# A change to a kernel

A Trainium2 kernel in raw Bass. Each change is traced through the code before it is run; then its result is given, and at the end why.

## The inputs

The reference program's inputs, by name, type and shape:

~~~text
x: float32 [4, 2048, 512]
ctx_768: float32 [4, 77, 384]
g_xattn: float32 [1]
g_ffn: float32 [1]
L0_xattn_Wq: float32 [512, 512]
L0_xattn_Wk: float32 [384, 512]
L0_xattn_Wv: float32 [384, 512]
L0_xattn_Wo: float32 [512, 512]
L0_xattn_bo: float32 [512]
L0_ffn_w_gate: float32 [2048, 512]
L0_ffn_w_up: float32 [2048, 512]
L0_ffn_w_down: float32 [512, 2048]
~~~

## The kernel

This version passes the check below. Parts that the changes do not touch are left out, as marked.

~~~python
from contextlib import ExitStack
import concourse.bass as bass
from concourse import mybir
ALU = mybir.AluOpType
ACT = mybir.ActivationFunctionType
AX = mybir.AxisListType.X
F32 = mybir.dt.float32
F32R = mybir.dt.float32r
BF16 = mybir.dt.bfloat16
I16 = mybir.dt.int16
P = 128
BATCH, SEQ, DIM = 4, 2048, 512
KEYS, CTX = 77, 384
HEADS, HEAD = 8, 64
INNER = HEADS * HEAD
FFN = 2048
TILES = BATCH * SEQ // P
TILES_PER_BATCH = SEQ // P
PAIRS = TILES // 2
BATCH_PAIRS = TILES_PER_BATCH // 2
DC = DIM // P
CC = CTX // P
HP = HEADS // 2
PAIR_KEYS = 2 * KEYS
ALL_KEYS = HEADS * KEYS
HALF_KEYS = ALL_KEYS // 2
KC = -(-ALL_KEYS // P)
LAST_ROWS = ALL_KEYS - (KC - 1) * P
# ... lines 29 to 31 left out
WEIGHT = DC * FFN
SCALE = float(HEAD) ** -0.5
EPS = 1e-5
QMAX = 127.0
ROUND = float(3 << 22)
# ... lines 37 to 39 left out
def gated_block(nc, x_tok, x_feat, ctx_t, wk, wv, wq_t, wo, bo, gates, wg_t, wu_t, wd_t, out, a_scr, v_scr):
    with ExitStack() as keep:
        def sb(name, shape, dt):
            return keep.enter_context(nc.sbuf_tensor(name, shape, dt))
        ident_f = sb("ident_f", [P, P], F32)
        ident_b = sb("ident_b", [P, P], BF16)
        neg_half = sb("neg_half", [P, 1], F32)
        w_gate = sb("w_gate", [P, DC, FFN], BF16)
        w_up = sb("w_up", [P, DC, FFN], BF16)
# ... lines 49 to 60 stand in the diff
        def sem(name):
            return ctx.enter_context(nc.semaphore(name))
        ctx_sb = sb("ctx_sb", [P, CC, BATCH * KEYS], F32)
        wk_sb = sb("wk_sb", [P, CC, INNER], F32)
        wv_sb = sb("wv_sb", [P, CC, INNER], F32)
        wq_sb = sb("wq_sb", [P, HP, DIM], F32)
        wo_sb = sb("wo_sb", [P, HP, DIM], F32)
        wq_sum = sb("wq_sum", [P, HP], F32)
        wq_mean = sb("wq_mean", [P, HP], F32)
# ... lines 70 to 86 stand in the diff
        gate_q = sb("gate_q", [P, 1], F32)
        up_q = sb("up_q", [P, 1], F32)
        gate_sq = sb("gate_sq", [P, 1], F32)
        down_q = sb("down_q", [P, 1], F32)
        k_ps = ctx.enter_context(nc.psum_tensor("k_ps", [P, 4, 512], F32))
# ... lines 92 to 150 stand in the diff
                nc.gpsimd.memset(k_pairs[:, :, :, :], 0.0).then_inc(zeros_ready, 1)
                nc.gpsimd.memset(v_pairs[:, :, :], 0.0).then_inc(zeros_ready, 1)
                nc.gpsimd.memset(neg_half[:, :], -0.5)
                nc.gpsimd.memset(ident_f[:, :], 0.0).then_inc(idents_zeroed, 1)
                nc.gpsimd.memset(ident_b[:, :], 0.0).then_inc(idents_zeroed, 1)
                pool.wait_ge(idents_zeroed, 2)
                for m in (ident_f, ident_b):
                    nc.gpsimd.affine_select(out=m[:, :], in_=m[:, :], compare_op=ALU.not_equal, fill=1.0, base=0,
# ... lines 159 to 206 stand in the diff
                act.wait_ge(k_done, 1)
                for q in range(HP):
                    for h in range(2):
                        rows = slice(HEAD * h, HEAD * (h + 1))
# ... lines 211 to 213 left out
                last.then_inc(k_taken, 1)
                act.wait_ge(v_done, 1)
                for q in range(HP):
                    last = nc.scalar.activation(v_t[:, q, :], v_ps[:, q, 0:BATCH * KEYS], ACT.Copy)
                last.then_inc(v_taken, 1)
                act.wait_ge(gates_spread, 1)
# ... lines 220 to 254 stand in the diff
                nc.vector.tensor_scalar(wq_mean[:, :], wq_sum[:, :], 1.0 / DIM, None, ALU.mult).then_inc(wq_meaned, 1)
                dve.wait_ge(wq_meaned, 1)
# ... lines 257 to 312 stand in the diff
                dve.wait_ge(units_step, 3)
                nc.vector.tensor_tensor(gate_sq[:, :], gate_q[:, :], gate_q[:, :], ALU.mult).then_inc(units_step, 1)
                dve.wait_ge(units_step, 4)
                nc.vector.tensor_tensor(hidden_unit[:, :], gate_sq[:, :], up_q[:, :], ALU.mult)
# ... lines 317 to 323 stand in the diff
    with ExitStack() as ctx:
        def sb(name, shape, dt):
            return ctx.enter_context(nc.sbuf_tensor(name, shape, dt))
# ... lines 327 to 333 stand in the diff
        v_sb = sb("v_sb", [P, 2, KC, DIM], F32R)
        probs = sb("probs", [P, PROBS], F32)
# ... lines 336 to 371 left out
        s_ps = ctx.enter_context(nc.psum_tensor("s_ps", [P, 2, 512], F32))
        gu_ps = ctx.enter_context(nc.psum_tensor("gu_ps", [P, 2, 2, 512], F32))
        o_ps = ctx.enter_context(nc.psum_tensor("o_ps", [P, 512], F32))
        y_ps = ctx.enter_context(nc.psum_tensor("y_ps", [P, 512], F32))
        scores = s_ps[:, :, 0:HALF_KEYS].rearrange("p s (h j) -> p s h j", j=KEYS)
        pt_ps = s_ps[:, :, :].rearrange("p s n -> p (s n)")
        ht_ps = [gu_ps[:, 0, n, :].bitcast(BF16) for n in range(2)]
# ... lines 379 to 391 stand in the diff
        pt_done, pt_high_done, pt_low_done = sem("pt_done"), sem("pt_high_done"), sem("pt_low_done")
        attn_done, x1_done = sem("attn_done"), sem("x1_done")
# ... lines 394 to 411 left out
        class Step:
            def __init__(self, eng, k, o, values=()):
                self.k, self.o, self.fixed = k, o, isinstance(k, int)
                self.held = {}
                if not self.fixed:
                    self.held = {c: 2 * k + (o + c) for c in values}
                    for value in self.held.values():
                        eng.compute_val(value)
            def count(self, c):
                return self.held[c] if c in self.held else 2 * self.k + (self.o + c)
            def before(self, d):
                return self.count(d)
            def through(self, d):
                return self.count(d + 1)
            def par(self, d):
                return (self.o + d) % 2
            def pair(self, d):
# ... lines 429 to 436 stand in the diff
        def wait(eng, s, value):
            if not isinstance(value, int) or value > 0:
                eng.wait_ge(s, value)
        def steps(eng, step, values):
            for t in (-1, 0, 1):
                step(Step(eng, t // 2, t % 2))
            with eng.Fori(1, PAIRS - 2) as k:
                for o in range(2):
# ... lines 445 to 505 stand in the diff
                for t in range(TILES - 4, TILES):
                    step(Step(sp, t // 2, t % 2))
                for n in range(2):
                    sp.wait_ge(y_stored[n], 16 * PAIRS)
            @block.gpsimd
            def _(pool):
                nc.gpsimd.memset(probs[:, ALL_KEYS:ALL_KEYS + 1], 1.0).then_inc(ones_placed, 1)
                def low_part(s, d):
# ... lines 514 to 519 stand in the diff
                def step(s):
                    if s.has(2):
                        root(var1_ready, s, 2, rstd1, var_eps1, rstd1_done)
                    if s.has(1):
                        root(var2_ready, s, 1, rstd2, var_eps2, rstd2_done)
                    if s.has(3):
                        low_part(s, 3)
                start = Step(pool, 0, 0)
# ... lines 528 to 540 stand in the diff
                    nc.scalar.activation(probs_used, probs_used, ACT.Exp, scale=rstd1[:, 0:1]).then_inc(exp_done, 1)
# ... lines 542 to 547 left out
                def probs_high(s, d):
                    wait(act, pt_done, s.through(d))
                    wait(act, attn_done, s.before(d))
                    nc.scalar.activation(pt_high[:, :], pt_ps[:, 0:PROBS], ACT.Copy).then_inc(pt_high_done, 1)
# ... lines 552 to 563 left out
                def step(s):
                    if s.has(0):
                        square_quarter(s, 0)
                        square_quarter(s, 1)
                    if s.has(1):
                        probs_high(s, 1)
                    if s.has(0):
                        square_quarter(s, 2)
                        square_quarter(s, 3)
                    if s.has(3):
                        high_part(s, 3)
                    if s.has(0):
                        mark_hidden(s)
                    if s.has(1):
                        mark_input(s, 1)
                    if s.has(2):
# ... lines 580 to 595 stand in the diff
                                    last = nc.tensor.matmul(s_ps[:, n, 0:HALF_KEYS], x_part[:, s.par(d), c, :],
                                                            a_sb[:, a, c, n * HALF_KEYS:(n + 1) * HALF_KEYS],
                                                            start=(c == 0 and x_part is xf_high and a == 0),
                                                            stop=(c == DC - 1 and x_part is xf_low))
                    if chunks[-1] == DC - 1:
                        last.then_inc(scores_done, 1)
                def transpose_probs(s, d):
                    wait(pe, probs_ready, s.through(d))
                    for c in range(KC):
                        cols = P if c < KC - 1 else LAST_ROWS + 1
                        last = nc.tensor.transpose(pt_ps[0:cols, P * c:P * (c + 1)], probs[:, P * c:P * c + cols], ident_f[:, :])
                    last.then_inc(pt_done, 1)
# ... lines 608 to 614 stand in the diff
                            last = nc.tensor.matmul(o_ps[:, :], pt[0:rows, P * c:P * (c + 1)], v_sb[0:rows, v, c, :],
                                                    start=(c == 0 and pt is pt_high and v == 0),
                                                    stop=(c == KC - 1 and pt is pt_low))
                    last.then_inc(attn_done, 1)
                def gate_up(s, n):
# ... lines 620 to 627 left out
                    last.then_inc(gu_done[n], 1)
# ... lines 629 to 648 left out
                def step(s):
# ... lines 650 to 668 left out
                    if s.has(1):
# ... lines 670 to 676 stand in the diff
                def aggregate(mean_var, stats, stats_done, s, d, aggr_done):
# ... lines 678 to 681 left out
                def input_stats(s, d):
# ... lines 683 to 685 left out
                    nc.vector.tensor_scalar(var_eps1[:, :], mean_var1[:, 1:2], EPS, None, ALU.add).then_inc(var1_ready, 1)
                def shift_scores(s, d):
                    wait(dve, scores_done, s.through(d))
# ... lines 689 to 769 left out
                def step(s):
# ... lines 771 to 795 left out
                    if s.has(1):
                        hidden_unit_scale(s, 1)
# ... lines 798 to 803 stand in the diff
def kernel(x, ctx_768, g_xattn, g_ffn, L0_xattn_Wq, L0_xattn_Wk, L0_xattn_Wv, L0_xattn_Wo, L0_xattn_bo,
# ... lines 805 to 812 left out
    arrays = {
        "x_tok": np.ascontiguousarray(tiles),
        "x_feat": np.ascontiguousarray(tiles.reshape(TILES, P, DC, P).transpose(0, 3, 2, 1)),
# ... lines 816 to 823 left out
        "wu_t": rows(np.asarray(L0_ffn_w_up).T).reshape(P, WEIGHT),
        "wd_t": rows(np.asarray(L0_ffn_w_down).T).reshape(P, WEIGHT),
    }
# ... lines 827 to 834 stand in the diff
~~~

## The check

Each version is built for the chip and then run in the instruction-level simulator with its race detector on. The run must end, and the outputs must be finite and agree with the reference within bounds. A version can fail by a data race, a semaphore race, a deadlock, NaN or inf, wrong values, a read of memory that it has not written, or a refusal by the build. The simulator fills memory that was never written with NaN and refuses most reads of bytes that still belong to an earlier tile.

## Change 1, to the kernel above

~~~diff
--- before.py
+++ after.py
@@ -49,12 +49,16 @@
         w_down = sb("w_down", [P, FC, DIM], BF16)
         hidden_unit = sb("hidden_unit", [P, 1], F32)
         down_unit = sb("down_unit", [P, 1], F32)
-        prepare(nc, ctx_t, wk, wv, wq_t, wo, bo, gates, wg_t, wu_t, wd_t, a_scr, v_scr, ident_f, ident_b,
-                neg_half, w_gate, w_up, w_down, hidden_unit, down_unit)
+        a_raw = sb("a_raw", [P, DC, ALL_KEYS], F32)
+        v_raw = sb("v_raw", [P, KC, DIM], F32)
+        xf_sb = sb("xf_sb", [P, 2, DC, P], F32)
+        xf_loaded = [keep.enter_context(nc.semaphore(f"xf_loaded{n}")) for n in range(2)]
+        prepare(nc, x_feat, ctx_t, wk, wv, wq_t, wo, bo, gates, wg_t, wu_t, wd_t, a_scr, v_scr, ident_f, ident_b,
+                neg_half, w_gate, w_up, w_down, hidden_unit, down_unit, a_raw, v_raw, xf_sb, xf_loaded)
         run_tiles(nc, x_tok, x_feat, out, a_scr, v_scr, ident_f, ident_b, neg_half, w_gate, w_up, w_down,
-                  hidden_unit, down_unit)
-def prepare(nc, ctx_t, wk, wv, wq_t, wo, bo, gates, wg_t, wu_t, wd_t, a_scr, v_scr, ident_f, ident_b,
-            neg_half, w_gate, w_up, w_down, hidden_unit, down_unit):
+                  hidden_unit, down_unit, a_raw, v_raw, xf_sb, xf_loaded)
+def prepare(nc, x_feat, ctx_t, wk, wv, wq_t, wo, bo, gates, wg_t, wu_t, wd_t, a_scr, v_scr, ident_f, ident_b,
+            neg_half, w_gate, w_up, w_down, hidden_unit, down_unit, a_raw, v_raw, xf_sb, xf_loaded):
     with ExitStack() as ctx:
         def sb(name, shape, dt):
             return ctx.enter_context(nc.sbuf_tensor(name, shape, dt))
@@ -70,17 +74,14 @@
         k_pairs = sb("k_pairs", [P, HP, BATCH, PAIR_KEYS], F32)
         v_t = sb("v_t", [P, HP, BATCH * KEYS], F32)
         v_pairs = sb("v_pairs", [P, HP, ALL_KEYS], F32)
-        a_split = sb("a_split", [P, 2, 2, ALL_KEYS], F32R)
-        v_split = sb("v_split", [P, 2, 2, DIM], F32R)
-        v_gated = sb("v_gated", [P, DIM], F32)
+        a_out = sb("a_out", [P, 2, ALL_KEYS], F32)
+        v_out = sb("v_out", [P, 2, DIM], F32)
         bo_sb = sb("bo_sb", [1, DIM], F32)
-        bo_gated = sb("bo_gated", [1, DIM], F32)
-        bo_split = sb("bo_split", [1, 2, DIM], F32R)
         ones = sb("ones", [P, P], F32)
         gate_row = sb("gate_row", [1, 2], F32)
         gate_tanh = sb("gate_tanh", [P, 2], F32)
         staged = sb("staged", [P, 2, WEIGHT], F32)
-        part_sums = sb("part_sums", [P, 3, 16], F32)
+        part_sums = sb("part_sums", [P, 3, WEIGHT // 512], F32)
         row_sums = sb("row_sums", [P, 3], F32)
         unit = sb("unit", [P, 3], F32)
         inv_unit = sb("inv_unit", [P, 3], F32)
@@ -92,59 +93,64 @@
         v_ps = ctx.enter_context(nc.psum_tensor("v_ps", [P, 4, 512], F32))
         misc_ps = v_ps[:, 3, :]
         V_RING = 3
-        kv_loaded, q_loaded, wo_loaded = sem("kv_loaded"), sem("q_loaded"), sem("wo_loaded")
+        PIECES = 4
+        PIECE = WEIGHT // PIECES
+        ctx_loaded, wk_loaded, wv_loaded = sem("ctx_loaded"), sem("wk_loaded"), sem("wv_loaded")
+        q_loaded, wo_loaded = sem("q_loaded"), sem("wo_loaded")
         gates_loaded, bo_loaded = sem("gates_loaded"), sem("bo_loaded")
-        weight_loaded = [sem(f"weight_loaded{m}") for m in range(3)]
+        weight_loaded = [[sem(f"weight_loaded{m}_{p}") for p in range(PIECES)] for m in range(3)]
         ones_ready, zeros_ready, idents_zeroed = sem("ones_ready"), sem("zeros_ready"), sem("idents_zeroed")
         idents_ready = sem("idents_ready")
         k_done, v_done = sem("k_done"), sem("v_done")
         k_taken, v_taken, v_placed = sem("k_taken"), sem("v_taken"), sem("v_placed")
         wq_summed, wq_meaned, wq_centred = sem("wq_summed"), sem("wq_meaned"), sem("wq_centred")
-        gates_spread, tanh_done = sem("gates_spread"), sem("tanh_done")
-        a_done, a_high, a_low = sem("a_done"), sem("a_high"), sem("a_low")
-        vo_done, vo_gated, vo_high, vo_low = sem("vo_done"), sem("vo_gated"), sem("vo_high"), sem("vo_low")
-        bo_scaled, bo_high, bo_low = sem("bo_scaled"), sem("bo_high"), sem("bo_low")
+        gates_spread, tanh_done, bo_scaled = sem("gates_spread"), sem("tanh_done"), sem("bo_scaled")
+        a_done, a_taken = sem("a_done"), sem("a_taken")
+        vo_done, vo_taken = sem("vo_done"), sem("vo_taken")
         a_stored = [sem(f"a_stored{s}") for s in range(2)]
         v_stored = [sem(f"v_stored{s}") for s in range(2)]
         bo_stored = sem("bo_stored")
-        parts_summed, rows_summed, total_done = sem("parts_summed"), sem("rows_summed"), sem("total_done")
-        unit_done, inv_done = sem("unit_done"), sem("inv_done")
-        weight_scaled, weight_clipped, weight_done = sem("weight_scaled"), sem("weight_clipped"), sem("weight_done")
+        rows_summed, total_done, unit_done, inv_done = sem("rows_summed"), sem("total_done"), sem("unit_done"), sem("inv_done")
+        parts_summed, weight_scaled = sem("parts_summed"), sem("weight_scaled")
+        weight_clipped, weight_done = sem("weight_clipped"), sem("weight_done")
         units_step = sem("units_step")
+        def chunk_rows(c):
+            return P if c < KC - 1 else LAST_ROWS
         def chunk_pairs(c):
-            rows = P if c < KC - 1 else LAST_ROWS
-            return rows, range(c * P // PAIR_KEYS, (c * P + rows - 1) // PAIR_KEYS + 1)
+            return range(c * P // PAIR_KEYS, (c * P + chunk_rows(c) - 1) // PAIR_KEYS + 1)
+        def piece(m, p):
+            return staged[:, m % 2, PIECE * p:PIECE * (p + 1)]
         with nc.Block() as block:
             @block.sync
             def _(sp):
-                sp.dma_start(ctx_sb[:, :, :], ctx_t).then_inc(kv_loaded, 16)
-                sp.dma_start(wk_sb[:, :, :], wk).then_inc(kv_loaded, 16)
-                sp.dma_start(wv_sb[:, :, :], wv).then_inc(kv_loaded, 16)
+                sp.dma_start(ctx_sb[:, :, :], ctx_t).then_inc(ctx_loaded, 16)
+                sp.dma_start(wk_sb[:, :, :], wk).then_inc(wk_loaded, 16)
+                sp.dma_start(wv_sb[:, :, :], wv).then_inc(wv_loaded, 16)
                 sp.dma_start(wq_sb[:, :, :], wq_t).then_inc(q_loaded, 16)
                 sp.dma_start(wo_sb[:, :, :], wo).then_inc(wo_loaded, 16)
-                sp.dma_start(staged[:, 0, :], wg_t).then_inc(weight_loaded[0], 16)
-                sp.dma_start(staged[:, 1, :], wu_t).then_inc(weight_loaded[1], 16)
-                for b in range(BATCH):
+                for m, w in enumerate((wg_t, wu_t)):
+                    for p in range(PIECES):
+                        sp.dma_start(piece(m, p), w[:, PIECE * p:PIECE * (p + 1)]).then_inc(weight_loaded[m][p], 16)
+                for n in range(2):
+                    sp.dma_start(xf_sb[:, n, :, :], x_feat[n]).then_inc(xf_loaded[n], 16)
+                sp.wait_ge(bo_scaled, 1)
+                sp.dma_start(v_raw[LAST_ROWS:LAST_ROWS + 1, KC - 1, :], bo_sb[:, :]).then_inc(bo_stored, 16)
+                for b in range(1, BATCH):
+                    sp.dma_start(v_scr[b, LAST_ROWS:LAST_ROWS + 1, KC - 1, :], bo_sb[:, :]).then_inc(bo_stored, 16)
+                for b in range(1, BATCH):
                     for c in range(DC):
                         n = b * DC + c
-                        sp.wait_ge(a_low, n + 1)
-                        sp.dma_start(a_scr[b, :, :, c, :], a_split[:, n % 2, :, :].bitcast(F32)).then_inc(a_stored[n % 2], 16)
+                        sp.wait_ge(a_taken, n + 1)
+                        sp.dma_start(a_scr[b, :, c, :], a_out[:, n % 2, :]).then_inc(a_stored[n % 2], 16)
                     for c in range(KC):
                         n = b * KC + c
-                        rows = P if c < KC - 1 else LAST_ROWS
-                        sp.wait_ge(vo_low, n + 1)
-                        sp.dma_start(v_scr[b, 0:rows, :, c, :],
-                                     v_split[0:rows, n % 2, :, :].bitcast(F32)).then_inc(v_stored[n % 2], 16)
-                sp.wait_ge(weight_done, 1)
-                sp.dma_start(staged[:, 0, :], wd_t).then_inc(weight_loaded[2], 16)
-                sp.wait_ge(bo_low, 1)
-                for b in range(BATCH):
-                    sp.dma_start(v_scr[b, LAST_ROWS:LAST_ROWS + 1, :, KC - 1, :],
-                                 bo_split[:, :, :].bitcast(F32)).then_inc(bo_stored, 16)
+                        rows = chunk_rows(c)
+                        sp.wait_ge(vo_taken, n + 1)
+                        sp.dma_start(v_scr[b, 0:rows, c, :], v_out[0:rows, n % 2, :]).then_inc(v_stored[n % 2], 16)
                 sp.wait_ge(bo_stored, 16 * BATCH)
                 for s in range(2):
-                    sp.wait_ge(a_stored[s], 16 * BATCH * DC // 2)
-                    sp.wait_ge(v_stored[s], 16 * BATCH * KC // 2)
+                    sp.wait_ge(a_stored[s], 16 * len(range(DC, BATCH * DC)[s::2]))
+                    sp.wait_ge(v_stored[(KC + s) % 2], 16 * len(range(KC, BATCH * KC)[s::2]))
             @block.gpsimd
             def _(pool):
                 nc.gpsimd.memset(ones[:, :], 1.0).then_inc(ones_ready, 1)
@@ -159,48 +165,91 @@
                                             pattern=[[-1, P]], channel_multiplier=1).then_inc(idents_ready, 1)
             @block.tensor
             def _(pe):
-                pe.wait_ge(kv_loaded, 48)
-                for ps, w, done in ((k_ps, wk_sb, k_done), (v_ps, wv_sb, v_done)):
+                def project(ps, w, done):
                     for q in range(HP):
                         for c in range(CC):
                             last = nc.tensor.matmul(ps[:, q, 0:BATCH * KEYS], w[:, c, P * q:P * (q + 1)], ctx_sb[:, c, :],
                                                     start=(c == 0), stop=(c == CC - 1))
                     last.then_inc(done, 1)
+                def fold_keys(b):
+                    for c in range(DC):
+                        n = b * DC + c
+                        if n >= 2:
+                            pe.wait_ge(a_taken, n - 1)
+                        for q in range(HP):
+                            half = 2 * (n % 2) + q // 2
+                            col = (q % 2) * PAIR_KEYS
+                            last = nc.tensor.matmul(k_ps[:, half, col:col + PAIR_KEYS], wq_sb[:, q, P * c:P * (c + 1)],
+                                                    k_pairs[:, q, b, :], start=True, stop=True)
+                        last.then_inc(a_done, 1)
+                def fold_values(b):
+                    pe.wait_ge(v_placed, b + 1)
+                    for c in range(KC):
+                        n = b * KC + c
+                        if n >= V_RING:
+                            pe.wait_ge(vo_taken, n - V_RING + 1)
+                        rows, pairs = chunk_rows(c), chunk_pairs(c)
+                        for q in pairs:
+                            last = nc.tensor.matmul(v_ps[0:rows, n % V_RING, :], v_pairs[:, q, P * c:P * c + rows],
+                                                    wo_sb[:, q, :], start=(q == pairs[0]), stop=(q == pairs[-1]))
+                        last.then_inc(vo_done, 1)
+                def total(m):
+                    pe.wait_ge(rows_summed, m + 1)
+                    nc.tensor.matmul(misc_ps[:, 4 + m:5 + m], ones[:, :], row_sums[:, m:m + 1],
+                                     start=True, stop=True).then_inc(total_done, 1)
+                pe.wait_ge(ctx_loaded, 16)
+                pe.wait_ge(wk_loaded, 16)
+                project(k_ps, wk_sb, k_done)
+                pe.wait_ge(wv_loaded, 16)
+                project(v_ps, wv_sb, v_done)
                 pe.wait_ge(ones_ready, 1)
                 pe.wait_ge(gates_loaded, 16)
                 pe.wait_ge(v_taken, 1)
                 nc.tensor.matmul(misc_ps[:, 0:2], ones[0:1, :], gate_row[0:1, :], start=True, stop=True).then_inc(gates_spread, 1)
                 pe.wait_ge(wq_centred, 1)
                 pe.wait_ge(k_taken, 1)
+                fold_keys(0)
                 pe.wait_ge(wo_loaded, 16)
-                for b in range(BATCH):
-                    for c in range(DC):
-                        n = b * DC + c
-                        if n >= 2:
-                            pe.wait_ge(a_low, n - 1)
-                        for q in range(HP):
-                            half = 2 * (n % 2) + q // 2
-                            col = (q % 2) * PAIR_KEYS
-                            last = nc.tensor.matmul(k_ps[:, half, col:col + PAIR_KEYS], wq_sb[:, q, P * c:P * (c + 1)],
-                                                    k_pairs[:, q, b, :], start=True, stop=True)
-                        last.then_inc(a_done, 1)
-                    pe.wait_ge(v_placed, b + 1)
-                    for c in range(KC):
-                        n = b * KC + c
-                        if n >= V_RING:
-                            pe.wait_ge(vo_gated, n - V_RING + 1)
-                        rows, pairs = chunk_pairs(c)
-                        for q in pairs:
-                            last = nc.tensor.matmul(v_ps[0:rows, n % V_RING, :], v_pairs[:, q, P * c:P * c + rows],
-                                                    wo_sb[:, q, :], start=(q == pairs[0]), stop=(q == pairs[-1]))
-                        last.then_inc(vo_done, 1)
                 pe.wait_ge(tanh_done, 1)
-                for m in range(3):
-                    pe.wait_ge(rows_summed, m + 1)
-                    nc.tensor.matmul(misc_ps[:, 4 + m:5 + m], ones[:, :], row_sums[:, m:m + 1],
-                                     start=True, stop=True).then_inc(total_done, 1)
+                fold_values(0)
+                total(0)
+                fold_keys(1)
+                fold_values(1)
+                total(1)
+                fold_keys(2)
+                fold_values(2)
+                fold_keys(3)
+                fold_values(3)
+                total(2)
             @block.scalar
             def _(act):
+                def take_keys(b, c):
+                    n = b * DC + c
+                    act.wait_ge(a_done, n + 1)
+                    if b == 0:
+                        there = a_raw[:, c, :]
+                    else:
+                        there = a_out[:, n % 2, :]
+                        if n >= DC + 2:
+                            act.wait_ge(a_stored[n % 2], 16 * ((n - DC) // 2))
+                    nc.scalar.activation(there.rearrange("p (s n) -> p s n", s=2),
+                                         k_ps[:, 2 * (n % 2):2 * (n % 2) + 2, 0:HALF_KEYS], ACT.Copy).then_inc(a_taken, 1)
+                def take_values(b, c):
+                    n = b * KC + c
+                    rows = chunk_rows(c)
+                    act.wait_ge(vo_done, n + 1)
+                    if b == 0:
+                        there = v_raw[0:rows, c, :]
+                    else:
+                        there = v_out[0:rows, n % 2, :]
+                        if n >= KC + 2:
+                            act.wait_ge(v_stored[n % 2], 16 * ((n - KC) // 2))
+                    nc.scalar.activation(there, v_ps[0:rows, n % V_RING, :], ACT.Copy,
+                                         scale=gate_tanh[0:rows, 0:1]).then_inc(vo_taken, 1)
+                def scale_weight(m, p):
+                    act.wait_ge(inv_done, m + 1)
+                    nc.scalar.activation(piece(m, p), piece(m, p), ACT.Copy,
+                                         scale=inv_unit[:, m:m + 1]).then_inc(weight_scaled, 1)
                 act.dma_start(gate_row[:, :], gates).then_inc(gates_loaded, 16)
                 act.dma_start(bo_sb[:, :], bo).then_inc(bo_loaded, 16)
                 act.wait_ge(zeros_ready, 2)
@@ -220,35 +269,64 @@
                 nc.scalar.activation(gate_tanh[:, :], misc_ps[:, 0:2], ACT.Tanh).then_inc(tanh_done, 1)
                 act.wait_ge(tanh_done, 1)
                 act.wait_ge(bo_loaded, 16)
-                nc.scalar.activation(bo_gated[:, :], bo_sb[:, :], ACT.Copy, scale=gate_tanh[0:1, 0:1]).then_inc(bo_scaled, 1)
-                act.wait_ge(bo_scaled, 1)
-                nc.scalar.activation(bo_split[:, 0, :], bo_gated[:, :], ACT.Copy).then_inc(bo_high, 1)
-                for b in range(BATCH):
-                    for c in range(DC):
-                        n = b * DC + c
-                        act.wait_ge(a_done, n + 1)
-                        if n >= 2:
-                            act.wait_ge(a_stored[n % 2], 16 * (n // 2))
-                        nc.scalar.activation(a_split[:, n % 2, 0, :].rearrange("p (s n) -> p s n", s=2),
-                                             k_ps[:, 2 * (n % 2):2 * (n % 2) + 2, 0:HALF_KEYS], ACT.Copy).then_inc(a_high, 1)
+                nc.scalar.activation(bo_sb[:, :], bo_sb[:, :], ACT.Copy, scale=gate_tanh[0:1, 0:1]).then_inc(bo_scaled, 1)
+                for c in range(DC):
+                    take_keys(0, c)
+                for c in range(KC):
+                    take_values(0, c)
+                    if c < PIECES:
+                        scale_weight(0, c)
+                for c in range(DC):
+                    take_keys(1, c)
+                for c in range(KC):
+                    take_values(1, c)
+                for p in range(PIECES):
+                    act.wait_ge(weight_done, p + 1)
+                    act.dma_start(piece(2, p), wd_t[:, PIECE * p:PIECE * (p + 1)]).then_inc(weight_loaded[2][p], 16)
+                for p in range(PIECES):
+                    scale_weight(1, p)
+                    take_keys(2, p)
+                for b in range(2, BATCH):
+                    if b > 2:
+                        for c in range(DC):
+                            take_keys(b, c)
                     for c in range(KC):
-                        n = b * KC + c
-                        rows = P if c < KC - 1 else LAST_ROWS
-                        act.wait_ge(vo_done, n + 1)
-                        if n >= 1:
-                            act.wait_ge(vo_low, n)
-                        nc.scalar.activation(v_gated[0:rows, :], v_ps[0:rows, n % V_RING, :], ACT.Copy,
-                                             scale=gate_tanh[0:rows, 0:1]).then_inc(vo_gated, 1)
-                        act.wait_ge(vo_gated, n + 1)
-                        if n >= 2:
-                            act.wait_ge(v_stored[n % 2], 16 * (n // 2))
-                        nc.scalar.activation(v_split[0:rows, n % 2, 0, :], v_gated[0:rows, :], ACT.Copy).then_inc(vo_high, 1)
-                for m in range(3):
-                    act.wait_ge(inv_done, m + 1)
-                    nc.scalar.activation(staged[:, m % 2, :], staged[:, m % 2, :], ACT.Copy,
-                                         scale=inv_unit[:, m:m + 1]).then_inc(weight_scaled, 1)
+                        take_values(b, c)
+                for p in range(PIECES):
+                    scale_weight(2, p)
             @block.vector
             def _(dve):
+                def place_values(b):
+                    if b >= 1:
+                        dve.wait_ge(vo_done, KC * b)
+                    for q in range(HP):
+                        for h in range(2):
+                            at = PAIR_KEYS * q + KEYS * h
+                            last = nc.vector.tensor_copy(v_pairs[HEAD * h:HEAD * (h + 1), q, at:at + KEYS],
+                                                         v_t[HEAD * h:HEAD * (h + 1), q, KEYS * b:KEYS * (b + 1)])
+                    last.then_inc(v_placed, 1)
+                def measure(m, p):
+                    parts = PIECE // 512
+                    dve.wait_ge(weight_loaded[m][p], 16)
+                    nc.vector.tensor_reduce(part_sums[:, m, parts * p:parts * (p + 1)],
+                                            piece(m, p).rearrange("p (s n) -> p s n", s=parts),
+                                            axis=AX, op=ALU.add, apply_absolute_value=True).then_inc(parts_summed, 1)
+                def sum_rows(m):
+                    dve.wait_ge(parts_summed, PIECES * (m + 1))
+                    nc.vector.tensor_reduce(row_sums[:, m:m + 1], part_sums[:, m, :], axis=AX, op=ALU.add).then_inc(rows_summed, 1)
+                def find_unit(m):
+                    dve.wait_ge(total_done, m + 1)
+                    nc.vector.tensor_scalar(unit[:, m:m + 1], misc_ps[:, 4 + m:5 + m], 1.0 / (DIM * FFN), EPS,
+                                            ALU.mult, ALU.max).then_inc(unit_done, 1)
+                    dve.wait_ge(unit_done, m + 1)
+                    nc.vector.reciprocal(inv_unit[:, m:m + 1], unit[:, m:m + 1]).then_inc(inv_done, 1)
+                def ternary(m, p, w):
+                    n = PIECES * m + p
+                    dve.wait_ge(weight_scaled, n + 1)
+                    nc.vector.tensor_scalar(piece(m, p), piece(m, p), 1.0, -1.0, ALU.min, ALU.max).then_inc(weight_clipped, 1)
+                    dve.wait_ge(weight_clipped, n + 1)
+                    nc.vector.tensor_scalar(w.rearrange("p c n -> p (c n)")[:, PIECE * p:PIECE * (p + 1)], piece(m, p),
+                                            ROUND, -ROUND, ALU.add, ALU.add).then_inc(weight_done, 1)
                 dve.wait_ge(q_loaded, 16)
                 nc.vector.tensor_reduce(wq_sum[:, :], wq_sb[:, :, :], axis=AX, op=ALU.add).then_inc(wq_summed, 1)
                 dve.wait_ge(wq_summed, 1)
@@ -257,56 +335,31 @@
                 for q in range(HP):
                     last = nc.vector.tensor_scalar(wq_sb[:, q, :], wq_sb[:, q, :], wq_mean[:, q:q + 1], None, ALU.subtract)
                 last.then_inc(wq_centred, 1)
-                dve.wait_ge(bo_high, 1)
-                nc.vector.tensor_tensor(bo_split[:, 1, :], bo_gated[:, :], bo_split[:, 0, :].bitcast(F32),
-                                        ALU.subtract).then_inc(bo_low, 1)
+                measure(0, 0)
                 dve.wait_ge(zeros_ready, 2)
                 dve.wait_ge(v_taken, 1)
-                for b in range(BATCH):
-                    if b >= 1:
-                        dve.wait_ge(vo_done, KC * b)
-                    for q in range(HP):
-                        for h in range(2):
-                            at = PAIR_KEYS * q + KEYS * h
-                            last = nc.vector.tensor_copy(v_pairs[HEAD * h:HEAD * (h + 1), q, at:at + KEYS],
-                                                         v_t[HEAD * h:HEAD * (h + 1), q, KEYS * b:KEYS * (b + 1)])
-                    last.then_inc(v_placed, 1)
-                    for c in range(DC):
-                        n = b * DC + c
-                        dve.wait_ge(a_high, n + 1)
-                        nc.vector.tensor_tensor(a_split[:, n % 2, 1, :].rearrange("p (s n) -> p s n", s=2),
-                                                k_ps[:, 2 * (n % 2):2 * (n % 2) + 2, 0:HALF_KEYS],
-                                                a_split[:, n % 2, 0, :].bitcast(F32).rearrange("p (s n) -> p s n", s=2),
-                                                ALU.subtract).then_inc(a_low, 1)
-                    for c in range(KC):
-                        n = b * KC + c
-                        rows = P if c < KC - 1 else LAST_ROWS
-                        dve.wait_ge(vo_high, n + 1)
-                        nc.vector.tensor_tensor(v_split[0:rows, n % 2, 1, :], v_gated[0:rows, :],
-                                                v_split[0:rows, n % 2, 0, :].bitcast(F32), ALU.subtract).then_inc(vo_low, 1)
-                def measure(m):
-                    dve.wait_ge(weight_loaded[m], 16)
-                    nc.vector.tensor_reduce(part_sums[:, m, :], staged[:, m % 2, :].rearrange("p (s n) -> p s n", s=16),
-                                            axis=AX, op=ALU.add, apply_absolute_value=True).then_inc(parts_summed, 1)
-                    dve.wait_ge(parts_summed, m + 1)
-                    nc.vector.tensor_reduce(row_sums[:, m:m + 1], part_sums[:, m, :], axis=AX, op=ALU.add).then_inc(rows_summed, 1)
-                    dve.wait_ge(total_done, m + 1)
-                    nc.vector.tensor_scalar(unit[:, m:m + 1], misc_ps[:, 4 + m:5 + m], 1.0 / (DIM * FFN), EPS,
-                                            ALU.mult, ALU.max).then_inc(unit_done, 1)
-                    dve.wait_ge(unit_done, m + 1)
-                    nc.vector.reciprocal(inv_unit[:, m:m + 1], unit[:, m:m + 1]).then_inc(inv_done, 1)
-                def ternary(m, w):
-                    dve.wait_ge(weight_scaled, m + 1)
-                    nc.vector.tensor_scalar(staged[:, m % 2, :], staged[:, m % 2, :], 1.0, -1.0,
-                                            ALU.min, ALU.max).then_inc(weight_clipped, 1)
-                    dve.wait_ge(weight_clipped, m + 1)
-                    nc.vector.tensor_scalar(w, staged[:, m % 2, :], ROUND, -ROUND, ALU.add, ALU.add).then_inc(weight_done, 1)
-                measure(0)
-                measure(1)
-                ternary(0, w_gate[:, :, :].rearrange("p c n -> p (c n)"))
-                ternary(1, w_up[:, :, :].rearrange("p c n -> p (c n)"))
-                measure(2)
-                ternary(2, w_down[:, :, :].rearrange("p c n -> p (c n)"))
+                place_values(0)
+                for p in range(1, PIECES):
+                    measure(0, p)
+                sum_rows(0)
+                measure(1, 0)
+                find_unit(0)
+                for p in range(1, PIECES):
+                    measure(1, p)
+                    ternary(0, p - 1, w_gate)
+                ternary(0, PIECES - 1, w_gate)
+                place_values(1)
+                sum_rows(1)
+                find_unit(1)
+                place_values(2)
+                for p in range(PIECES):
+                    ternary(1, p, w_up)
+                    measure(2, p)
+                sum_rows(2)
+                place_values(3)
+                find_unit(2)
+                for p in range(PIECES):
+                    ternary(2, p, w_down)
                 nc.vector.tensor_scalar(gate_q[:, :], unit[:, 0:1], 1.0 / QMAX, None, ALU.mult).then_inc(units_step, 1)
                 nc.vector.tensor_scalar(up_q[:, :], unit[:, 1:2], 1.0 / QMAX, None, ALU.mult).then_inc(units_step, 1)
                 nc.vector.tensor_scalar(down_q[:, :], unit[:, 2:3], 1.0 / QMAX, None, ALU.mult).then_inc(units_step, 1)
@@ -317,7 +370,7 @@
                 dve.wait_ge(tanh_done, 1)
                 nc.vector.tensor_tensor(down_unit[:, :], down_q[:, :], gate_tanh[:, 1:2], ALU.mult)
 def run_tiles(nc, x_tok, x_feat, out, a_scr, v_scr, ident_f, ident_b, neg_half, w_gate, w_up, w_down,
-              hidden_unit, down_unit):
+              hidden_unit, down_unit, a_raw, v_raw, xf_sb, xf_loaded):
     x_tok = x_tok.rearrange("(k o) p d -> k o p d", o=2)
     x_feat = x_feat.rearrange("(k o) p c t -> k o p c t", o=2)
     out = out.rearrange("(k o) p d -> k o p d", o=2)
@@ -327,7 +380,6 @@
         def sem(name):
             return ctx.enter_context(nc.semaphore(name))
         x_sb = sb("x_sb", [P, 2, DIM], F32)
-        xf_sb = sb("xf_sb", [P, 2, DC, P], F32)
         xf_high = sb("xf_high", [P, 2, DC, P], F32R)
         xf_low = sb("xf_low", [P, 2, DC, P], F32R)
         a_sb = sb("a_sb", [P, 2, DC, ALL_KEYS], F32R)
@@ -379,13 +431,15 @@
         xt_ps = gu_ps[:, 1, 0, 0:DIM // 2].bitcast(BF16)
         x_bits = x_marked[:, :].bitcast(BF16).rearrange("p (n two) -> p n two", two=2)
         h_bits = h_marked[:, :].bitcast(BF16).rearrange("p (n two) -> p n two", two=2)
+        v_parts = ((slice(0, P), slice(0, KC - 1)), (slice(0, LAST_ROWS + 1), slice(KC - 1, KC)))
         probs_used = probs[:, 0:ALL_KEYS]
         probs_by_half = probs_used.rearrange("p (s h j) -> p s h j", s=2, j=KEYS)
         probs_by_head = probs_used.rearrange("p (h j) -> p h j", j=KEYS)
         x_loaded = [sem(f"x_loaded{n}") for n in range(2)]
-        xf_loaded = [sem(f"xf_loaded{n}") for n in range(2)]
         y_stored = [sem(f"y_stored{n}") for n in range(2)]
         a_loaded, v_loaded = sem("a_loaded"), sem("v_loaded")
+        a_high_done, a_split_done = sem("a_high_done"), sem("a_split_done")
+        v_high_done, v_split_done = sem("v_high_done"), sem("v_split_done")
         xf_high_done, xf_low_done = sem("xf_high_done"), sem("xf_low_done")
         scores_done, max_done, shifted, exp_done = sem("scores_done"), sem("max_done"), sem("shifted"), sem("exp_done")
         sums_done, inv_done, probs_ready = sem("sums_done"), sem("inv_done"), sem("probs_ready")
@@ -429,8 +483,8 @@
                 return self.k + (self.o + d) // 2
             def loads(self, d):
                 return 16 * self.pair(d) + 16
-            def batch_loads(self, d):
-                return 16 * (self.pair(d) // BATCH_PAIRS) + 16
+            def batch_chunks(self, d, chunks):
+                return chunks * (self.pair(d) // BATCH_PAIRS) + chunks
             def has(self, d):
                 return not self.fixed or 0 <= 2 * self.k + self.o + d < TILES
         SP_VALUES = (1, 2, 3)
@@ -445,61 +499,60 @@
                     step(Step(eng, k, o, values))
             for t in range(TILES - 4, TILES):
                 step(Step(eng, t // 2, t % 2))
+        def steps_by_batch(eng, step, values, split_keys, split_values):
+            for t in (-1, 0, 1):
+                step(Step(eng, t // 2, t % 2))
+            with eng.Fori(1, BATCH) as b:
+                with eng.Fori(1, BATCH_PAIRS - 1) as k:
+                    for o in range(2):
+                        step(Step(eng, (b - 1) * BATCH_PAIRS + k, o, values))
+                k = (b - 1) * BATCH_PAIRS + (BATCH_PAIRS - 1)
+                split_keys(b)
+                step(Step(eng, k, 0, values))
+                split_values(b)
+                step(Step(eng, k, 1, values))
+                for o in range(2):
+                    step(Step(eng, k + 1, o, values))
+            with eng.Fori(PAIRS - BATCH_PAIRS + 1, PAIRS - 2) as k:
+                for o in range(2):
+                    step(Step(eng, k, o, values))
+            for t in range(TILES - 4, TILES):
+                step(Step(eng, t // 2, t % 2))
         with nc.Block() as block:
             @block.sync
             def _(sp):
-                def load_a(b):
-                    sp.dma_start(a_sb[:, :, :, :].bitcast(F32), a_scr[b]).then_inc(a_loaded, 16)
-                def load_v(b):
-                    sp.dma_start(v_sb[:, :, 0:KC - 1, :].bitcast(F32), v_scr[b, :, :, 0:KC - 1, :]).then_inc(v_loaded, 16)
-                    sp.dma_start(v_sb[0:LAST_ROWS + 1, :, KC - 1, :].bitcast(F32),
-                                 v_scr[b, 0:LAST_ROWS + 1, :, KC - 1, :]).then_inc(v_loaded, 16)
+                def load_folded(b):
+                    sp.wait_ge(a_split_done, DC * b)
+                    sp.dma_start(a_raw[:, :, :], a_scr[b]).then_inc(a_loaded, 16)
+                    sp.wait_ge(v_split_done, KC * b)
+                    sp.dma_start(v_raw[:, 0:KC - 1, :], v_scr[b, :, 0:KC - 1, :]).then_inc(v_loaded, 16)
+                    sp.dma_start(v_raw[0:LAST_ROWS + 1, KC - 1, :], v_scr[b, 0:LAST_ROWS + 1, KC - 1, :]).then_inc(v_loaded, 16)
                 def load_xf(s, d):
                     sp.dma_start(xf_sb[:, s.par(d), :, :], x_feat[s.pair(d), s.par(d)]).then_inc(xf_loaded[s.par(d)], 16)
                 def load_x(s, d):
                     sp.dma_start(x_sb[:, s.par(d), :], x_tok[s.pair(d), s.par(d)]).then_inc(x_loaded[s.par(d)], 16)
-                def step(s, before_store=None):
+                def step(s):
                     if s.has(4):
                         sp.wait_ge(xf_low_done, s.through(2))
                         load_xf(s, 4)
                     if s.has(3):
                         sp.wait_ge(x1_done, s.through(1))
                         load_x(s, 3)
-                    if before_store:
-                        before_store(s)
-                    if s.has(0):
-                        sp.wait_ge(a_loaded, 16)
+                    if s.has(0):
+                        sp.wait_ge(x1_done, 1)
                         sp.wait_ge(y_done, s.through(0))
                         sp.dma_start(out[s.pair(0), s.par(0)], y_sb[:, s.par(0), :]).then_inc(y_stored[s.par(0)], 16)
                 start = Step(sp, 0, 0)
-                load_xf(start, 0)
                 load_x(start, 0)
-                load_a(0)
-                load_xf(start, 1)
                 load_x(start, 1)
-                load_v(0)
                 sp.wait_ge(xf_low_done, 1)
                 load_xf(start, 2)
                 step(Step(sp, -1, 1))
-                def next_a(b):
-                    def issue(s):
-                        sp.wait_ge(scores_done, TILES_PER_BATCH * b)
-                        load_a(b)
-                    return issue
-                def next_v(b):
-                    def issue(s):
-                        sp.wait_ge(attn_done, TILES_PER_BATCH * b)
-                        load_v(b)
-                    return issue
                 with sp.Fori(1, BATCH) as b:
-                    with sp.Fori(0, BATCH_PAIRS - 2) as k:
+                    load_folded(b)
+                    with sp.Fori(0, BATCH_PAIRS) as k:
                         for o in range(2):
                             step(Step(sp, (b - 1) * BATCH_PAIRS + k, o, SP_VALUES))
-                    k = (b - 1) * BATCH_PAIRS + (BATCH_PAIRS - 2)
-                    step(Step(sp, k, 0, SP_VALUES))
-                    step(Step(sp, k, 1, SP_VALUES), next_a(b))
-                    step(Step(sp, k + 1, 0, SP_VALUES), next_v(b))
-                    step(Step(sp, k + 1, 1, SP_VALUES))
                 with sp.Fori(PAIRS - BATCH_PAIRS, PAIRS - 2) as k:
                     for o in range(2):
                         step(Step(sp, k, o, SP_VALUES))
@@ -514,6 +567,15 @@
                     wait(pool, xf_high_done, s.through(d))
                     nc.gpsimd.tensor_tensor(xf_low[:, s.par(d), :, :], xf_sb[:, s.par(d), :, :],
                                             xf_high[:, s.par(d), :, :].bitcast(F32), ALU.subtract).then_inc(xf_low_done, 1)
+                def split_keys(b):
+                    pool.wait_ge(a_high_done, DC * b + DC)
+                    nc.gpsimd.tensor_tensor(a_sb[:, 1, :, :], a_raw[:, :, :], a_sb[:, 0, :, :].bitcast(F32),
+                                            ALU.subtract).then_inc(a_split_done, DC)
+                def split_values(b):
+                    pool.wait_ge(v_high_done, KC * b + KC)
+                    for rows, c in v_parts:
+                        nc.gpsimd.tensor_tensor(v_sb[rows, 1, c, :], v_raw[rows, c, :], v_sb[rows, 0, c, :].bitcast(F32),
+                                                ALU.subtract).then_inc(v_split_done, c.stop - c.start)
                 def root(ready, s, d, rstd, var_eps, done):
                     wait(pool, ready, s.through(d))
                     nc.gpsimd.tensor_tensor(rstd[:, :], var_eps[:, :], neg_half[:, :], ALU.pow).then_inc(done, 1)
@@ -528,13 +590,23 @@
                 low_part(start, 0)
                 low_part(start, 1)
                 root(var1_ready, start, 0, rstd1, var_eps1, rstd1_done)
-                steps(pool, step, (2, 3, 4))
+                split_values(0)
+                steps_by_batch(pool, step, (2, 3, 4), split_keys, split_values)
             @block.scalar
             def _(act):
                 def high_part(s, d):
                     wait(act, xf_loaded[s.par(d)], s.loads(d))
                     wait(act, scores_done, s.before(d - 1))
                     nc.scalar.activation(xf_high[:, s.par(d), :, :], xf_sb[:, s.par(d), :, :], ACT.Copy).then_inc(xf_high_done, 1)
+                def split_keys(b):
+                    act.wait_ge(a_loaded, 16 * b)
+                    act.wait_ge(scores_done, TILES_PER_BATCH * b)
+                    nc.scalar.activation(a_sb[:, 0, :, :], a_raw[:, :, :], ACT.Copy).then_inc(a_high_done, DC)
+                def split_values(b):
+                    wait(act, v_loaded, 32 * b)
+                    wait(act, attn_done, TILES_PER_BATCH * b)
+                    for rows, c in v_parts:
+                        nc.scalar.activation(v_sb[rows, 0, c, :], v_raw[rows, c, :], ACT.Copy).then_inc(v_high_done, c.stop - c.start)
                 def exponentials(s, d):
                     wait(act, rstd1_done, s.through(d))
                     wait(act, shifted, s.through(d))
@@ -580,16 +652,22 @@
                         exponentials(s, 2)
                 start = Step(act, 0, 0)
                 high_part(start, 0)
+                for c in range(DC):
+                    nc.scalar.activation(a_sb[:, 0, c, :], a_raw[:, c, :], ACT.Copy).then_inc(a_high_done, 1)
                 high_part(start, 1)
+                split_values(0)
                 exponentials(start, 0)
-                steps(act, step, (0, 1, 2, 3, 4))
+                steps_by_batch(act, step, (0, 1, 2, 3, 4), split_keys, split_values)
             @block.tensor
             def _(pe):
-                def make_scores(s, d, chunks):
+                def make_scores(s, d, chunks, first=False):
                     wait(pe, xf_low_done, s.through(d))
                     wait(pe, pt_low_done, s.before(d))
-                    wait(pe, a_loaded, s.batch_loads(d))
+                    if not first:
+                        wait(pe, a_split_done, s.batch_chunks(d, DC))
                     for c in chunks:
+                        if first:
+                            wait(pe, a_split_done, c + 1)
                         for x_part, parts in ((xf_high, (0, 1)), (xf_low, (0,))):
                             for a in parts:
                                 for n in range(2):
@@ -608,7 +686,7 @@
                 def attend(s, d):
                     wait(pe, pt_low_done, s.through(d))
                     wait(pe, x1_done, s.before(d))
-                    wait(pe, v_loaded, 2 * s.batch_loads(d))
+                    wait(pe, v_split_done, s.batch_chunks(d, KC))
                     for c in range(KC):
                         rows = P if c < KC - 1 else LAST_ROWS + 1
                         for pt, v in ((pt_high, 0), (pt_high, 1), (pt_low, 0)):
@@ -670,7 +748,7 @@
                         transpose_input(s, 1)
                     if s.has(0):
                         down(s, 1)
-                make_scores(Step(pe, 0, 0), 0, range(DC))
+                make_scores(Step(pe, 0, 0), 0, range(DC), first=True)
                 steps(pe, step, (0, 1, 2, 3))
             @block.vector
             def _(dve):
@@ -798,6 +876,10 @@
                     if s.has(0):
                         finish(s)
                 start = Step(dve, 0, 0)
+                for c in range(DC):
+                    wait(dve, a_high_done, c + 1)
+                    nc.vector.tensor_tensor(a_sb[:, 1, c, :], a_raw[:, c, :], a_sb[:, 0, c, :].bitcast(F32),
+                                            ALU.subtract).then_inc(a_split_done, 1)
                 input_stats(start, 0)
                 shift_scores(start, 0)
                 steps(dve, step, (0, 1, 2, 3))
@@ -827,8 +909,8 @@
     nc = bacc.Bacc("TRN2", target_bir_lowering=False, num_devices=1)
     args = [nc.dram_tensor(f"in_{n}", a.shape, mybir.dt.from_np(a.dtype), kind="ExternalInput").ap() for n, a in arrays.items()]
     args.append(nc.dram_tensor("y", [TILES, P, DIM], F32, kind="ExternalOutput").ap())
-    args.append(nc.dram_tensor("a_scr", [BATCH, P, 2, DC, ALL_KEYS], F32, kind="Internal").ap())
-    args.append(nc.dram_tensor("v_scr", [BATCH, P, 2, KC, DIM], F32, kind="Internal").ap())
+    args.append(nc.dram_tensor("a_scr", [BATCH, P, DC, ALL_KEYS], F32, kind="Internal").ap())
+    args.append(nc.dram_tensor("v_scr", [BATCH, P, KC, DIM], F32, kind="Internal").ap())
     gated_block(nc, *args)
     r = run_bass_kernel_spmd(nc, [{f"in_{n}": a for n, a in arrays.items()}], core_ids=[0])
     return np.asarray(r.results[0]["y"]).reshape(BATCH, SEQ, DIM)
~~~

### Trace

1. Hunks in order.
   - Allocation: `xf_sb` and `xf_loaded` move to `keep`, and `a_raw` and `v_raw` come in there.
   - Prepare buffers: the split buffers go, `a_out` and `v_out` come in, and `bo_sb` is scaled in place.
   - Prepare semaphores: weights get four pieces each. `a_taken` and `vo_taken` replace the high/low/gated semaphores.
   - Prepare `sync`: stores only batches 1 to 3, prefetches `xf_sb`, and places the bias row.
   - Prepare `tensor`: `fold_keys`, `fold_values` and `total` are interleaved.
   - Prepare `scalar`: `take_keys`, `take_values` and `scale_weight` are interleaved, and the third weight is loaded from here.
   - Prepare `vector`: piecewise `measure`, `find_unit` and `ternary`.
   - `run_tiles`: raw loads, splitting on ACT, Pool and DVE, `steps_by_batch`, and new counts on `a_split_done` and `v_split_done`.
   - Scratch shapes lose the split dimension.

2. SBUF in prepare, bytes per partition.
   - `keep`: 512 + 256 + 3·16384 + 12 = 49932, plus `a_raw` 4·616·4 = 9856, `v_raw` 5·512·4 = 10240 and `xf_sb` 4096, gives 74124.
   - Prepare: 3696 + 6144 + 6144 + 8192 + 8192 + 9856 + 4928 + 9856 + 4928 + 4096 + 2048 + 512 + 65536 = 134128, plus small tensors of 292.
   - The total is 208544 against 224 KiB − 16 KiB = 212992, the figure the Trainium skill's SBUF page gives as about 208 KiB. About 4.3 KiB remain, more than padding of the roughly dozen small tensors should take. The `run_tiles` total cannot be formed, since lines 336 to 371 are left out.

3. Start of prepare. PE waits `ctx_loaded` and `wk_loaded`, projects keys into `k_ps`, then values into `v_ps` after `wv_loaded`. The gate matmul to `misc_ps` (bank 3 of `v_ps`) waits `v_taken`, so ACT's reads of that bank are over. ACT waits `gates_spread` before its Tanh, then scales `bo_sb` after `bo_loaded`. The in-place scaling is finished before the bias DMAs by `sp.wait_ge(bo_scaled, 1)`. That part is ordered.

4. `fold_keys(0)` by hand. n = 0 and 1 go to banks 0–1 and 2–3. n = 2 waits `a_taken` ≥ 1 and n = 3 waits ≥ 2. ACT runs `take_keys(0, 0..3)` with nothing between and waits `a_done` 1, 2, 3, 4. For b = 0 there is no store wait. So `a_taken` reaches 4 and PE finishes `fold_keys(0)`.

5. `fold_values(0)` by hand. `ALL_KEYS` = 616, so `KC` = 5 and `LAST_ROWS` = 104; `V_RING = 3`. PE first waits `v_placed` ≥ 1. DVE reaches `place_values(0)` after `measure(0, 0)` and `v_taken`, and for b = 0 it has no `vo_done` wait, so this is met.
   - c = 0, 1, 2 fill banks 0, 1, 2 with no wait; `vo_done` = 3.
   - c = 3: `pe.wait_ge(vo_taken, n - V_RING + 1)` is `vo_taken` ≥ 1.
   - c = 4: `vo_taken` ≥ 2.
   `total(0)` stands after all five in PE's program.

6. Does ACT supply `vo_taken` = 2 on its own? Its loop is `take_values(0, c)` then `if c < PIECES: scale_weight(0, c)`.
   - c = 0: waits `vo_done` ≥ 1, evacuates bank 0, `vo_taken` = 1.
   - Then `scale_weight(0, 0)` issues `act.wait_ge(inv_done, m + 1)`, which is `inv_done` ≥ 1.
   - `take_values(0, 1)`, the second increment of `vo_taken`, comes only after this wait in ACT's stream.

7. Who raises `inv_done` to 1? Only `find_unit(0)` on DVE, by the reciprocal, after `dve.wait_ge(total_done, m + 1)`, i.e. `total_done` ≥ 1. Only `total(m)` on PE increments `total_done`, and `total(0)` is the first. PE gets there only after c = 4 of `fold_values(0)`, which holds at `vo_taken` ≥ 2.

8. The cycle, closed with values. PE waits for `vo_taken` 2 (value 1). ACT waits for `inv_done` 1 (value 0). DVE waits for `total_done` 1 (value 0). Could another stream break it? `vo_taken` is incremented nowhere but in `take_values`, and only ACT calls that. `inv_done` and `total_done` in prepare have no other source. SP at this point is held at `a_taken` ≥ 5 for b = 1, and Pool has finished. Each engine's waits are taken in its own program order; PE's reordering, by the Trainium skill's TensorE page, is only LDWEIGHTS being pulled ahead, so the later `total(0)` cannot pass the blocked matmul. Timing does not matter either: a ring of three covers chunks 0 to 2, chunk 3 needs one evacuation, and chunk 4 needs the second.

9. Could the removed form have avoided this? There ACT evacuated every chunk of every batch before the first scaling, and PE's totals came after all folds. The new interleaving is what places the scaling between two evacuations.

10. Remaining prepare places, briefly. `weight_loaded[2]` reloads piece p only after `weight_done` ≥ p + 1, the `ternary` of weight 0's piece p, so slot 0 is free. `a_out` reuse at n = 6 waits `a_stored[0]` ≥ 16, met by the store of n = 4. For n = 7 of values, `v_stored[1]` ≥ 16 follows the store of n = 5. The final counts for SP are 6 stores per key slot, and 8 and 7 for the value slots, with `(KC + s) % 2` matching the parity. None of these is reached past batch 0.

11. `run_tiles`, briefly. `steps_by_batch` covers pairs 1..6, 7, 8, then 9..16, 17..24, 25..29 and the last four tiles, so none is skipped or repeated. `split_keys(1)` stands before tile-step 14 and waits `scores_done` ≥ 16; `split_values(1)` follows step 14 and waits `attn_done` ≥ 16. Raw reloads wait `a_split_done` ≥ 4b and `v_split_done` ≥ 5b. First use of `xf_sb` waits `xf_loaded` ≥ 16, raised by the prepare DMAs. No fault shows in the printed lines.

12. Build points. `w.rearrange` is now called on the tensor `w_gate` itself instead of on a slice; the language shows `tensor.rearrange`, so this is a small risk only. Compute increments of `DC` are larger than 1, while the Trainium skill's overview says compute semaphores step by 1; whether the builder refuses this is not shown.

13. Weighing. The PE–ACT–DVE cycle of steps 5 to 8 is certain on every schedule and is met in prepare, in the first batch, before any output. A build refusal is only possible. The forecast is that the run stops with PE, ACT and DVE waiting on one another.

Verdict before the run: it deadlocks (chance of passing: 3 in 100).

### Result

The version deadlocked.

~~~text
DeadlockException: Deadlock detected!
simulate(): machine quiescent with 62 timeline(s) still parked — deadlock:
  core 0 I-211: parked on SemWait { wait: SyncWait { sync_type: semaphore, id: 139, ant_name: Some("vo_taken"), wait_mode: sem_ge_imm, wait_value: Some(2), wait_reg: None }, receive_overhead_ns: 29 }
  core 0 I-355: parked on SemWait { wait: SyncWait { sync_type: semaphore, id: 148, ant_name: Some("inv_done"), wait_mode: sem_ge_imm, wait_value: Some(1), wait_reg: None }, receive_overhead_ns: 8 }
[cut]
~~~

## Trying a fix

Steps 5 to 8 found this fault: I-211 parked on `vo_taken` 2 is PE's wait before chunk 4, and I-355 parked on `inv_done` 1 is ACT's wait in `scale_weight(0, 0)`. The message is cut after these two. All five evacuations must precede the first scaling.

~~~diff
--- before.py
+++ after.py
@@ -275,8 +275,7 @@
                 for c in range(KC):
                     take_values(0, c)
-                    if c < PIECES:
-                        scale_weight(0, c)
-                for c in range(DC):
-                    take_keys(1, c)
+                for p in range(PIECES):
+                    scale_weight(0, p)
+                    take_keys(1, p)
                 for c in range(KC):
                     take_values(1, c)
~~~

ACT now raises `vo_taken` to 5 before it waits for `inv_done`, so PE reaches `total(0)`. The scaling is still interleaved, now with `take_keys(1, p)`, as batch 2 does. PE needs no later evacuation before `total(0)`, and totals 1 and 2 already precede their scalings without a cycle. Counts and space are unchanged. The remaining risk is a race or a wrong count in `run_tiles`, which the deadlock hid and whose lines are partly left out. Chance of passing: 85 in 100.

The patched version passed the check.

The run confirms that the cycle is gone and that no second fault shows in the simulator; the patched version was not run on a chip. The patch cures the fault. "All five evacuations must precede the first scaling" is false: two suffice, since chunk 4 needs `vo_taken` ≥ 2. The patch gives up the interleaving of weight 0's scaling with batch 0's value evacuations; by the printed waits, starting the scaling after `take_values(0, 1)` would also break the cycle.

## Why change 1 failed

An engine may wait inside a loop that frees a ring only for something whose producer needs no slot that this loop frees after the wait. This follows from each engine's program order and `V_RING = 3`. Before the change, ACT evacuated every chunk of every batch before any weight scaling.

A chip would hang too: no other printed increment satisfies these waits. Chip: not run.

The trace in hindsight. The forecast before the run was right, and steps 5 to 8 decided it.

The 208544 bytes of step 2, the 6, 8 and 7 stores of step 10 and the pair ranges of step 11 recount the same. Step 2 took `w_down` as 16384 bytes although `FC` is in left-out lines, and step 11 rests partly on left-out step bodies.

The result settles the doubts of step 12 at build: the simulator ran the version, so `w.rearrange` and increments of `DC` were accepted. The patched version passing the check also bears out steps 10 and 11 in the simulator. On a chip: not run.

To carry over. When work on one engine is interleaved into a loop that also frees a small ring, write out which ring slot each producer needs before the instruction that the interleaved work waits for, and check that the freeing steps before that wait are enough.
